# A change to a kernel

A Trainium2 kernel in raw Bass. Each change is traced through the code before it is run; then its result is given, and at the end why.

## The inputs

The reference program's inputs, by name, type and shape:

~~~text
x: float32 [100000, 16]
src: int32 [50000]
dst: int32 [50000]
edge_attr_2: float32 [50000, 2]
edge_attr_8: float32 [50000, 8]
edge_weight: float32 [50000]
node_vec1: float32 [100000, 1]
L0_gnn_weight: float32 [16]
L0_gnn_self_loop_weight: float32 []
L1_gnn_weight: float32 [4, 4, 16, 16]
L2_gnn_ln_g_n: float32 [16]
L2_gnn_ln_b_n: float32 [16]
L2_gnn_We_n: float32 [8, 128]
L2_gnn_be_n: float32 [128]
L2_gnn_Wr_n: float32 [16, 8]
L2_gnn_b_n: float32 [8]
L2_gnn_ln_g_r: float32 [16]
L2_gnn_ln_b_r: float32 [16]
L2_gnn_We_r: float32 [8, 128]
L2_gnn_be_r: float32 [128]
L2_gnn_Wr_r: float32 [16, 8]
L2_gnn_b_r: float32 [8]
L3_gnn_W_msg_tp: float32 [16, 8, 16]
L3_gnn_W_msg_lin: float32 [16, 16]
L3_gnn_W_upd_tp: float32 [16, 16, 16]
L3_gnn_W_upd_lin: float32 [16, 16]
~~~

## The kernel

This version passes the check below. Parts that the changes do not touch are left out, as marked.

~~~python
import concourse.bass as bass
from concourse import mybir
from contextlib import ExitStack
P = 128
N, E, D = 100000, 50000, 16
COLS = 784
NPAD = P * COLS
BC = 14
NB = COLS // BC
BW = BC * D
CH = 112
NCH = COLS // CH
CW = CH * D
PER = CH // BC
FULL = N // COLS
LAST = N - FULL * COLS
WIDE = FULL // 16 * 16
ET = E // P
REST = E - ET * P
EC = 392
VS, GS = 14, 28
NAT = ET + 1
T = 448
G = 8
GROUPS = T // G
RING = 4
ROUNDS = GROUPS // RING
FD, FS = 21, 13
D_EW, D_SRC, D_LO, D_HI, D_REV, D_FWD = 0, 1, 2, 3, 4, 12
S_FWD, S_UV, S_DST, S_LO, S_HI = 0, 8, 10, 11, 12
T2 = 8
A9 = T2 + 1
HALF = 8
ZW = 448
EPS = 1e-5
class Steps:
    def __init__(self, eng, sem):
        self.eng, self.sem, self.base, self.turn, self.per, self.k = eng, sem, 0, 0, 0, 0
    def begin(self, turn, per):
        self.turn, self.per, self.k = turn, per, 0
    def end(self, turns):
        assert self.k == self.per, (self.k, self.per)
        self.base += self.per * turns
        self.begin(0, 0)
    def close(self):
        self.base += self.k
        self.begin(0, 0)
    def did(self, instruction):
        self.k += 1
        instruction.then_inc(self.sem, 1)
    def settle(self):
        self.eng.wait_ge(self.sem, self.turn * self.per + (self.base + self.k))
def build_gnn(nc, x_in, src_in, dst_in, attr2_in, attr8_in, attr8_rev_in, ew_in, w0_in, slw_in, w1_in,
# ... lines 54 to 57 left out
    ALU, ACT, AX = mybir.AluOpType, mybir.ActivationFunctionType, mybir.AxisListType
    NORM_MSG = float((D * T2) ** -0.5)
    NORM_UPD = float((D * D) ** -0.5)
    NORM_LIN = float(D ** -0.5)
    ctx = ExitStack()
    with ctx:
        def sb(name, shape, dt=f32):
            return ctx.enter_context(nc.sbuf_tensor(name, shape, dt))
        def sem(name):
            return ctx.enter_context(nc.semaphore(name))
        table = nc.dram_tensor("table", (NPAD, D), f32)
        rec_by = [nc.dram_tensor("edges_by_dst", (P * T, FD), f32),
                  nc.dram_tensor("edges_by_src", (P * T, FS), f32)]
        scan = [nc.dram_tensor(f"scan{s}", (P, T * BW), f32) for s in range(2)]
# ... lines 72 to 75 left out
        work = sb("work", [P, 9216])
# ... lines 77 to 87 left out
        small = sb("small", [P, 5 * CH])
# ... lines 89 to 94 left out
        w0 = sb("w0", [P, D])
        slw1 = sb("slw1", [P, 1])
        gains = [sb(f"gain{s}", [P, 1]) for s in range(2)]
        shifts = [sb(f"shift{s}", [P, 1]) for s in range(2)]
# ... lines 99 to 103 left out
        wrraw = [sb(f"wrraw{s}", [P, D]) for s in range(2)]
        wuraw = sb("wuraw", [P, D])
        at = 0
        def stage(words, dt=f32):
            nonlocal at
            at += words
            ap = x[:, at - words:at]
            return ap.bitcast(dt) if dt != f32 else ap
        ids = [stage(EC, i32), stage(EC, i32)]
        ew_s = stage(EC)
        a2_s, a8_s, r8_s = stage(EC * 2), stage(EC * T2), stage(EC * T2)
        ki = [stage(EC, i32) for _ in range(6)]
        OH = h[:, 0:NB * EC // 2].bitcast(bf16).rearrange("p (j u) -> p j u", j=NB)
        JG = NB * GS
        before_g, value = work[:, 0:JG], work[:, JG:2 * JG]
        pre = [work[:, 2 * JG:3 * JG], work[:, 3 * JG:4 * JG]]
        wa = 4 * JG
        tiny = [work[:, wa + 64 * i:wa + 64 * i + NB] for i in range(4)]
        tiny_i = work[:, wa + 256:wa + 256 + NB].bitcast(i32)
        posf = [work[:, wa + 320 + 32 * i:wa + 320 + 32 * i + GS] for i in range(2)]
        posi = [work[:, wa + 384 + 32 * i:wa + 384 + 32 * i + GS].bitcast(i32) for i in range(6)]
        first128 = work[:, wa + 600:wa + 600 + P]
        first_col = work[:, wa + 728:wa + 729]
        onesf = work[:, wa + 730:wa + 730 + P]
        zeros = work[:, wa + 860:wa + 860 + ZW]
        iotaT = work[:, wa + 1310:wa + 1310 + T]
        hitT = work[:, wa + 1760:wa + 1760 + T]
        keyb = [work[:, wa + 2210 + 196 * s:wa + 2406 + 196 * s].bitcast(bf16) for s in range(2)]
        at_lo = [work[:, i * 1024:(i + 1) * 1024] for i in range(2)]
        spread = [work[:, 2048 + i * G * BW:2048 + (i + 1) * G * BW] for i in range(2)]
        acc = [work[:, 5632 + i * G * BW:5632 + (i + 1) * G * BW] for i in range(2)]
        tin = [work[:, i * CW:(i + 1) * CW] for i in range(2)]
        sq = [work[:, (2 + i) * CW:(3 + i) * CW] for i in range(2)]
        nat_at = 0
        def late(words):
            nonlocal nat_at
            nat_at += words
            return natD[:, nat_at - words:nat_at]
# ... lines 142 to 152 left out
        W4 = W1
        uA, tA = prod[:, 0:CW], prod[:, 0:CW]
        assert nat_at <= NAT * FD, nat_at
        sq2 = natS[:, 0:CW]
        small2 = natS[:, 4096:4096 + 4 * CH]
        wide = [natS[:, i * 1024:(i + 1) * 1024] for i in range(4)]
        rt = work[:, 0:2 * CW]
        tC, tD = work[:, 2 * CW:3 * CW], work[:, 3 * CW:4 * CW]
        halves = [work[:, 4 * CW + i * 512:4 * CW + (i + 1) * 512] for i in range(4)]
        psK = ctx.enter_context(nc.psum_tensor("psK", [P, 2048], f32))
        psX = ctx.enter_context(nc.psum_tensor("psX", [P, 2048], f32))
        psT = psX[:, 0:512]
        psP = [psX[:, 512:1024], psX[:, 1024:1536]]
        psR = psX[:, 1536:2048]
        raw = [psR[:, 256 + i * P:256 + (i + 1) * P] for i in range(2)]
        psQ = [psX[:, 0:1024], psX[:, 1024:2048]]
        masks = sem("masks")
        cleared = sem("cleared")
        ids_in = sem("ids_in")
        attrs_in = sem("attrs_in")
        small_in = sem("small_in")
        weights = sem("weights")
        x_in_sem = sem("x_in")
        unstaged = sem("unstaged")
        copied = sem("copied")
        zeroed = [sem(f"zeroed{s}") for s in range(2)]
        in_block = sem("in_block")
        counted = sem("counted")
        places = [sem(f"places{s}") for s in range(2)]
        firstT = sem("firstT")
        hits = sem("hits")
        kept = sem("kept")
        placed = [sem(f"placed{s}") for s in range(2)]
        expanded = sem("expanded")
        late_in = sem("late_in")
        w4_psum = sem("w4_psum")
        w4_ready = sem("w4_ready")
        stored = sem("stored")
        dve_step = sem("dve_step")
        names = ("taken", "bandT", "bandS", "prod", "used", "preact", "silu", "hats", "hatsraw",
                 "abs", "lo", "spread", "summed", "run")
        lacks = [("bandT", "bandS", "prod", "used", "preact", "silu", "hats", "hatsraw"),
                 ("taken", "preact", "silu"),
                 ("taken", "preact", "silu", "hats", "hatsraw"),
                 ("taken", "hats", "hatsraw")]
        ed = [{n: sem(f"e{l}_{n}") for n in names if n not in lacks[l]} for l in range(4)]
        gath = [sem(f"gath{k}") for k in range(RING)]
        rec_in = [sem(f"rec{k}") for k in range(RING)]
        run_out = [sem(f"out{p}") for p in range(2)]
        nnames = ("load0", "load1", "mixed", "relu", "took", "center", "square", "varsum", "sdev", "norm",
                  "floor", "center2", "square2", "varsum2", "store")
        lacks = [("load0", "load1", "mixed", "relu", "took", "floor", "center2", "square2", "varsum2"),
                 ("floor", "center2", "square2", "varsum2"), ("mixed", "varsum"),
                 ("mixed", "relu", "floor", "center2", "square2", "varsum2")]
        nd = [{n: sem(f"n{l}_{n}") for n in nnames if n not in lacks[l]} for l in range(4)]
        unames = ("loadA", "totalT", "totalS", "prod", "used", "half", "preact", "silu", "siluT", "siluS",
                  "update", "moved", "resid", "done")
        up = {n: sem(f"u_{n}") for n in unames}
        root_s = {n: sem(f"r_{n}") for n in ("rows", "rowsS", "sums", "added")}
        def v3(ap, f=D):
            return ap.rearrange("p (u f) -> p u f", f=f)
        def node_rows(t):
            return t.ap().rearrange("(p c) f -> p (c f)", p=P)
        def slots(s):
            return rec_by[s].ap().rearrange("(p t) f -> p (t f)", p=P)
        def at_chunk(t, c):
            return t[:, c * CW:(c + 1) * CW]
        FIELDS = [FD, FS]
        ORDER = [0, 1, 0, 1]
        LO, HI, ROW = [D_LO, S_LO], [D_HI, S_HI], [D_SRC, S_DST]
        def field(l, k, f, n=1):
            F = FIELDS[ORDER[l]]
            return v3(rec[k][:, 0:G * F], F)[:, :, f:f + n]
        GATHERED = 16 * G
        PAST_GATHERED = [l * ROUNDS * GATHERED for l in range(4)]
        PAST_REC = [l * ROUNDS * 16 for l in range(4)]
        PAST_OUT = [l * (GROUPS // 2) * 16 for l in range(4)]
        MASKS = 12
        CLEARED = 12
        IDS = 16 * 4
        ATTRS = 16 * 8
        SMALL = 16 * 2
        WEIGHTS = 16 * (2 + 8 * 13)
        LATE = 16 * 9
        NATIVE = 16 * NAT
        BLOCKS = [(0, 2), (2, 2), (4, 2), (6, 1)]
        QUADS = CH // 4
        DEEP = 4
        LAG = DEEP - 1
        def products(q):
            return (wide[q % DEEP].rearrange("p (u k i) -> p u k i", k=D, i=D),
                    halves[q % DEEP].rearrange("p (u k i) -> p u k i", k=D, i=D // 2))
        block = ctx.enter_context(nc.Block())
        @block.sync
        def _(sp):
            def load(o, i, signal):
                sp.dma_start(o, i).then_inc(signal, 16)
            sp.wait_ge(cleared, CLEARED)
            with nc.allow_non_contiguous_dma(reason="the last column of edges and small weights"):
                for t, a in zip(ids, (dst_in, src_in)):
# ... lines 253 to 259 left out
                def empty(s):
                    sp.dma_start(slots(s).rearrange("p (k w) -> p k w", w=ZW),
                                 zeros[:, None, :].to_broadcast([P, FIELDS[s] * T // ZW, ZW]))\
                        .then_inc(zeroed[s], 16)
                empty(0)
                load(w0[:, :], w0_in[None, :].to_broadcast([P, D]), small_in)
                load(slw1[:, :], slw_in[None, :].to_broadcast([P, 1]), small_in)
                sp.wait_ge(unstaged, 1)
                sp.wait_ge(copied, 6)
                for a, b in ((0, WIDE), (WIDE, FULL)):
                    load(x[a:b, :], x_in[a * COLS:b * COLS, :].rearrange("(p c) f -> p (c f)", c=COLS), x_in_sem)
# ... lines 271 to 289 left out
                for l in range(4):
                    s, e = ORDER[l], ed[l]
                    F = FIELDS[s]
                    def fetch(k, g):
                        sp.dma_start(rec[k][:, 0:G * F], slots(s)[:, bass.ds(g * (G * F), G * F)])\
                            .then_inc(rec_in[k], 16)
                    def keep_run(k, g):
                        sp.wait_ge(e["run"], G * g + G)
                        sp.dma_start(scan[l % 2].ap()[:, bass.ds(g * (G * BW), G * BW)], acc[k % 2])\
                            .then_inc(run_out[k % 2], 16)
                    if l < 2:
                        sp.wait_ge(placed[l], NATIVE)
                    for k in range(RING):
                        fetch(k, k)
# ... lines 304 to 307 left out
                    def refill(k, g):
                        sp.wait_ge(e["spread"], g + 1)
                        sp.wait_ge(e["lo"], g + 1)
                        fetch(k, g + RING)
                    refill(0, 0)
                    for k in range(1, RING):
                        refill(k, k)
                        keep_run(k - 1, k - 1)
                    for i in range(0, ROUNDS - 2):
                        for k in range(RING):
                            refill(k, i * RING + (RING + k))
                            keep_run((k - 1) % RING, i * RING + (RING + k - 1))
                    for g in range((ROUNDS - 1) * RING - 1, GROUPS):
                        keep_run(g % RING, g)
                    for p in range(2):
                        sp.wait_ge(run_out[p], PAST_OUT[l] + 16 * (GROUPS // 2))
                    for c in range(NCH):
                        if l < 3:
                            if c >= 2:
                                sp.wait_ge(nd[l + 1]["took"], c - 1)
                            to, signal = tin[c % 2], nd[l + 1][f"load{c % 2}"]
                        else:
                            if c >= 1:
                                sp.wait_ge(up["totalT"], c)
                            to, signal = tA, up["loadA"]
                        for j in range(0, PER):
                            t = sp.value_load(last[s][0:1, bass.ds(j + c * PER, 1)], min_val=0, max_val=T - 1)
                            sp.dma_start(to[:, bass.ds(j * BW, BW)], scan[l % 2].ap()[:, bass.ds(t * BW, BW)])\
                                .then_inc(signal, 16)
        @block.gpsimd
        def _(pool):
            pool.memset(ident[:, :], 0.0).then_inc(masks, 1)
            pool.memset(lower[:, :], 1.0).then_inc(masks, 1)
            pool.memset(rowmask[:, :], 1.0).then_inc(masks, 1)
            pool.memset(padmask[:, :], 1.0).then_inc(masks, 1)
# ... lines 343 to 359 left out
            def place(s):
                F, nat = FIELDS[s], (natD, natS)[s]
                pool.wait_ge(zeroed[s], 16)
                pool.wait_ge(copied, 6)
                for v in range(VS):
                    pool.wait_ge(places[s], v + 1)
                    for u in range(v * GS, min(v * GS + GS, NAT)):
                        n = REST if u == ET else P
                        pool.indirect_dma_start(
                            out=rec_by[s].ap(), out_offset=bass.IndirectOffsetOnAxis(ap=pos[s][0:n, u:u + 1], axis=0),
                            in_=nat[0:n, u * F:(u + 1) * F], in_offset=None).then_inc(placed[s], 16)
            place(0)
            for l in range(4):
# ... lines 373 to 375 left out
                def gather(k, i, first=False):
                    pool.wait_ge(rec_in[k], i * 16 + (PAST_REC[l] + 16))
                    if not first:
                        pool.wait_ge(used, i * RING + (k - RING + 1))
                    for u in range(G):
                        pool.indirect_dma_start(
                            out=rows[k][:, u * D:(u + 1) * D], out_offset=None, in_=table.ap(),
                            in_offset=bass.IndirectOffsetOnAxis(
                                ap=rec[k][:, u * F + f:u * F + f + 1].bitcast(i32), axis=0))\
                            .then_inc(gath[k], 16)
                pool.wait_ge(nd[l]["store"], 16 * NCH)
                for k in range(RING):
                    gather(k, 0, True)
# ... lines 389 to 393 left out
            def finish(c):
                xs = x[:, bass.ds(c * CW, CW)]
                pool.wait_ge(up["moved"], c + 1)
                pool.wait_ge(up["resid"], c + 1)
                nc.gpsimd.tensor_tensor(xs, xs, tC, ALU.add).then_inc(up["done"], 1)
            def update(c, first):
                xs = x[:, bass.ds(c * CW, CW)]
                for q in range(QUADS):
                    if q == 14 and not first:
                        finish(c - 1)
                    if q == 21:
                        nc.gpsimd.tensor_tensor(xs, xs, h[:, bass.ds(c * CW, CW)], ALU.add).then_inc(up["resid"], 1)
                    w, hf = products(q)
                    pool.wait_ge(up["used"], c * QUADS + (q + 1))
                    nc.gpsimd.tensor_tensor(hf, w[:, :, :, 0:8], w[:, :, :, 8:16], ALU.add).then_inc(up["half"], 1)
# ... lines 409 to 412 left out
        def _(pe):
            pe.wait_ge(masks, MASKS)
            def count(s):
# ... lines 416 to 425 left out
                pe.wait_ge(places[s], VS)
                nc.tensor.transpose(psK[:, 0:P], first128, ident[:, :]).then_inc(firstT, 1)
                pe.wait_ge(hits, s + 1)
                nc.tensor.matmul(psK[:, 512:512 + T], onesf, hitT, start=True, stop=True).then_inc(firstT, 1)
            count(0)
            count(1)
            pe.wait_ge(kept, 2)
            for l in range(4):
# ... lines 434 to 445 left out
                def sums(i, k, half, first=False):
# ... lines 447 to 451 left out
                    if not first:
                        pe.wait_ge(e["run"], q * G + (4 * half + 4 - G))
                    for t in range(4 * half, 4 * half + 4):
                        o = t // 2 * 512 + t % 2 * BW
# ... lines 456 to 458 left out
                def product(i, k, m, first):
                    g = i * RING + k
                    s, w = parts[m]
                    if m >= 2 or not first:
                        pe.wait_ge(e["used"], g * n + (m - 1))
                    nc.tensor.matmul(psP[m % 2][:, 0:w.shape[1]], featT[:, s * P:(s + 1) * P], w,
                                     start=True, stop=True).then_inc(e["prod"], 1)
                def root_rows(i, k):
                    pe.wait_ge(root_s["rows"], i * RING + (k + 1))
                    for b in range(BLOCKS[k][1]):
                        nc.tensor.transpose(psT[:, 256 + b * P:256 + (b + 1) * P], rootH[:, b * P:(b + 1) * P],
                                            ident[:, :])
                def root_products(i, k, first):
                    g = i * RING + k
                    pe.wait_ge(root_s["rowsS"], g + 1)
                    if not first:
                        pe.wait_ge(root_s["added"], g)
                    for b in range(BLOCKS[k][1]):
                        for s in range(2):
                            kk = nc.tensor.matmul(psR[:, b * P:(b + 1) * P],
                                                  rootT[:, (2 * s + b) * P:(2 * s + b + 1) * P],
                                                  Wroot[s], start=s == 0, stop=s == 1)
                    kk.then_inc(root_s["sums"], 1)
# ... lines 482 to 512 left out
            def sum_rows(c):
                pe.wait_ge(up["loadA"], c * (16 * PER) + 16 * PER)
                for b in range(CW // P):
                    k = nc.tensor.transpose(psK[:, b * P:(b + 1) * P], tA[:, b * P:(b + 1) * P], ident[:, :])
                k.then_inc(up["totalT"], 1)
            def silu_rows(c):
                pe.wait_ge(up["silu"], 2 * c + 2)
                for b in range(CW // P):
                    k = nc.tensor.transpose(psK[:, b * P:(b + 1) * P], tC[:, b * P:(b + 1) * P], ident[:, :])
                k.then_inc(up["siluT"], 1)
            def step_update(c):
                pe.wait_ge(up["siluS"], c + 1)
                for b in range(CW // P):
                    k = nc.tensor.matmul(psK[:, b * P:(b + 1) * P], rt[:, CW + b * P:CW + (b + 1) * P], Wfin,
                                         start=True, stop=True)
                k.then_inc(up["update"], 1)
            def step(c, first, last_one):
                for q in range(QUADS):
# ... lines 531 to 537 left out
                    if q == 15 and not last_one:
                        if not first:
                            pe.wait_ge(up["moved"], c)
                        else:
                            pe.wait_ge(up["totalS"], 2)
                        sum_rows(c + 1)
# ... lines 544 to 552 left out
            for c in range(1, NCH - 1):
                step(c, False, False)
            step(NCH - 1, False, True)
            silu_rows(NCH - 1)
            step_update(NCH - 1)
        @block.scalar
        def _(act):
            S = nc.scalar
            act.wait_ge(attrs_in, ATTRS)
            nd_, ns_ = v3(natD[:, :], FD), v3(natS[:, :], FS)
            S.activation(nd_[:, :, D_REV:D_REV + T2], v3(r8_s, T2)[:, 0:NAT, :], ACT.Copy).then_inc(copied, 1)
            S.activation(nd_[:, :, D_FWD + 1:D_FWD + A9], v3(a8_s, T2)[:, 0:NAT, :], ACT.Copy).then_inc(copied, 1)
            S.activation(nd_[:, :, D_EW], ew_s[:, 0:NAT], ACT.Copy).then_inc(copied, 1)
            S.activation(ns_[:, :, S_FWD:S_FWD + T2], v3(a8_s, T2)[:, 0:NAT, :], ACT.Copy).then_inc(copied, 1)
            S.activation(ns_[:, :, S_UV:S_UV + 2], v3(a2_s, 2)[:, 0:NAT, :], ACT.Copy).then_inc(copied, 1)
            sdevs = [small[:, 2 * CH:3 * CH], small[:, 3 * CH:4 * CH]]
            var = small[:, CH:2 * CH]
            total2, sdev2 = small2[:, 2 * CH:3 * CH], small2[:, 3 * CH:4 * CH]
            def square(n, c, which=""):
                act.wait_ge(n["center" + which], c + 1)
                S.activation(sq2 if which else sq[c % 2], at_chunk(h, c), ACT.Square).then_inc(n["square" + which], 1)
            def root(n, c):
                act.wait_ge(n["varsum"], c + 1)
                S.activation(sdevs[c % 2], var, ACT.Sqrt, bias=eps[:, :], scale=1.0 / D).then_inc(n["sdev"], 1)
            def store(n, c):
                act.wait_ge(n["norm"], c + 1)
                act.dma_start(at_chunk(node_rows(table), c), at_chunk(h, c)).then_inc(n["store"], 16)
            def nodes(l):
                n = nd[l]
                def relu(c):
                    act.wait_ge(n["mixed"], c + 1)
                    S.activation(tin[c % 2], tin[c % 2], ACT.Relu).then_inc(n["relu"], 1)
                if l == 2:
                    def root2(c):
                        act.wait_ge(n["varsum2"], c + 1)
                        S.activation(sdev2, total2, ACT.Sqrt).then_inc(n["sdev"], 1)
                    for c in range(NCH + 2):
                        if c >= 2:
                            root2(c - 2)
                        if c < NCH:
                            square(n, c)
                            if c:
                                act.wait_ge(n["center2"], c)
                            S.activation(uA, at_chunk(h, c), ACT.Relu).then_inc(n["relu"], 1)
                        if 1 <= c <= NCH:
                            square(n, c - 1, "2")
                        if c >= 2:
                            store(n, c - 2)
                    return
                if l == 1:
                    relu(0)
                for c in range(NCH + 1):
                    if l == 1 and c + 1 < NCH:
                        relu(c + 1)
                    if c:
                        root(n, c - 1)
                    if c < NCH:
                        square(n, c)
                    if c:
                        store(n, c - 1)
            def edges(l):
                e = ed[l]
                def hat_factors(i, k):
                    hv = hats[k % 2][:, :].rearrange("p (u c n) -> p u c n", c=2, n=4)
                    for m in range(4):
                        a = S.activation(hv[:, :, :, m], field(l, k, S_UV, 2), ACT.Abs, scale=1.5,
                                         bias=hatb[:, m:m + 1])
                    a.then_inc(e["hatsraw"], 1)
                    act.wait_ge(e["hatsraw"], i * RING + (k + 1))
                    S.activation(hats[k % 2][:, :], hats[k % 2][:, :], ACT.Relu, scale=-1.0, bias=one[:, :])\
                        .then_inc(e["hats"], 1)
                def partition_of(i, k, started):
                    par = k % 2
                    if started:
                        act.wait_ge(e["summed"], i * (RING * G) + (k - 1) * G)
                    for t in range(G):
                        a = S.activation(at_lo[par][:, t * P:(t + 1) * P], iota1[:, :], ACT.Abs,
                                         bias=field(l, k, LO[ORDER[l]])[:, t, :])
                    a.then_inc(e["abs"], 1)
                    act.wait_ge(e["abs"], i * RING + (k + 1))
                    S.activation(at_lo[par], at_lo[par], ACT.Relu, scale=-1.0, bias=one[:, :]).then_inc(e["lo"], 1)
                def root_rows(i, k):
                    o, nb = BLOCKS[k]
                    S.activation(rootH[:, 0:nb * P], h[:, bass.ds(i * (7 * P) + o * P, nb * P)], ACT.Copy)\
                        .then_inc(root_s["rows"], 1)
                def features(i, k):
                    act.wait_ge(e["bandT"], i * RING + (k + 1))
                    ps = psT[:, (k % 2) * P:(k % 2 + 1) * P]
                    if l == 2:
# ... lines 642 to 655 left out
                def group(i, k, started=True):
                    if l == 2 and k == 0:
                        root_rows(i, k)
                    if l:
                        features(i, k)
                    act.wait_ge(rec_in[k], i * 16 + (PAST_REC[l] + 16))
                    if l == 1:
                        hat_factors(i, k)
                    partition_of(i, k, started)
                    if l == 3:
                        act.wait_ge(e["preact"], i * RING + (k + 1))
                        S.activation(raw[k % 2], basis, ACT.Silu, scale=NORM_MSG).then_inc(e["silu"], 1)
                for k in range(RING):
                    group(0, k, k >= 2)
# ... lines 670 to 672 left out
            def expand():
                act.wait_ge(weights, WEIGHTS)
                for v in range(8):
                    m = rowmask[:, v:v + 1]
# ... lines 677 to 694 left out
            HW = CW // 2
            def copy_sums(c, half):
                S.activation(rt[:, half * HW:(half + 1) * HW], psK[:, half * HW:(half + 1) * HW], ACT.Copy)\
                    .then_inc(up["totalS"], 1)
            def silu(c, half):
                act.wait_ge(up["preact"], 2 * c + (half + 1))
                S.activation(tC[:, half * HW:(half + 1) * HW], tD[:, half * HW:(half + 1) * HW], ACT.Silu,
                             scale=NORM_UPD).then_inc(up["silu"], 1)
            def move(c, last_one=False):
                act.wait_ge(up["siluT"], c + 1)
                S.activation(rt[:, CW:2 * CW], psK[:, 0:CW], ACT.Copy).then_inc(up["siluS"], 1)
                if last_one:
                    return
                act.wait_ge(up["update"], c + 1)
                S.activation(tC, psK[:, 0:CW], ACT.Copy, scale=NORM_LIN).then_inc(up["moved"], 1)
            def store_out(c):
                for a, b in ((0, WIDE), (WIDE, FULL)):
                    act.dma_start(out[a * COLS:b * COLS, :].rearrange("(p c) f -> p (c f)", c=COLS)
                                  [:, bass.ds(c * CW, CW)], x[a:b, bass.ds(c * CW, CW)]).then_inc(stored, 16)
            def step(c, first, last_one):
                if not first:
                    silu(c - 1, 1)
                    move(c - 1)
                if not last_one:
                    act.wait_ge(up["totalT"], c + 2)
                    copy_sums(c + 1, 0)
                if not first:
                    act.wait_ge(up["done"], c)
                silu(c, 0)
                if not first:
                    store_out(c - 1)
                if not last_one:
                    act.wait_ge(up["prod"], c * QUADS + QUADS)
                    copy_sums(c + 1, 1)
            act.wait_ge(up["totalT"], 1)
            copy_sums(0, 0)
            copy_sums(0, 1)
# ... lines 732 to 736 left out
            move(NCH - 1, True)
            act.wait_ge(up["done"], NCH)
            store_out(NCH - 1)
            act.dma_start(out[FULL * COLS:N, :].rearrange("(p c) f -> p (c f)", p=1),
                          x[FULL:FULL + 1, 0:LAST * D]).then_inc(stored, 16)
            act.wait_ge(stored, 16 * (2 * NCH + 1))
        @block.vector
        def _(dve):
            V = nc.vector
            own = Steps(dve, dve_step)
            def clear(t, value=0.0):
                V.memset(t, value).then_inc(cleared, 1)
            for t in ids:
                clear(t[:, ET:EC].bitcast(f32))
# ... lines 751 to 764 left out
            def bc(ap, f=D):
                return ap[:, :, None].to_broadcast([P, ap.shape[1], f])
# ... lines 767 to 788 left out
            def sort(s):
# ... lines 790 to 792 left out
                V.tensor_tensor(OH[:, :, ET:EC], OH[:, :, ET:EC],
                                padmask[:, None, :].to_broadcast([P, NB, 2]), ALU.mult).then_inc(in_block, 1)
                A, B, C, I = tiny
                E4 = before_g.rearrange("p (b j g) -> p b j g", b=4, g=GS)
                all4 = psX[:, :].rearrange("p (b c) -> p b c", c=512)[:, :, 0:392]\
                    .rearrange("p b (j g) -> p b j g", g=GS)
                def b4(t):
                    return t.rearrange("p (b j) -> p b j", b=4)
# ... lines 801 to 809 left out
                a, b = C, I
                for m in (1, 2, 4, 8, 16, 32):
                    own.did(V.tensor_tensor(b[:, m:NB], a[:, m:NB], a[:, 0:NB - m], ALU.add))
                    own.did(V.tensor_copy(b[:, 0:m], a[:, 0:m]))
                    own.settle()
                    a, b = b, (A if b is I else I)
                own.did(V.tensor_scalar(last[s][:, :], a, -1.0, None, ALU.add))
                own.did(V.tensor_tensor(first128[:, 0:NB], a, C, ALU.subtract))
                own.settle()
                own.did(V.tensor_scalar(E4[:, :, :, 0], b4(first128[:, 0:NB]), 128.0, None, ALU.mult))
                own.settle()
                for g in range(1, GS):
                    own.did(V.tensor_tensor(E4[:, :, :, g], E4[:, :, :, g - 1], all4[:, :, :, g - 1], ALU.add))
                    own.settle()
                dve.wait_ge(counted, 2 * s + 2)
                own.did(V.tensor_tensor(pre[0].rearrange("p (b c) -> p b c", b=4),
                                        before_g.rearrange("p (b c) -> p b c", b=4),
                                        psK[:, :].rearrange("p (b c) -> p b c", c=512)[:, :, 0:392], ALU.add))
                own.settle()
                for v in range(VS):
                    hit = OH[:, :, v * GS:(v + 1) * GS]
                    now, nxt = v3(pre[v % 2], GS), v3(pre[(v + 1) % 2], GS)
                    own.did(V.tensor_tensor(v3(value, GS), hit, now, ALU.mult))
                    if v < VS - 1:
                        own.did(V.tensor_tensor(nxt, hit, now, ALU.add))
                    own.settle()
                    with nc.allow_low_precision(reason="one whole number below 2**24 and zeros"):
                        own.did(V.tensor_reduce(posi[0], value.rearrange("p (j g) -> p g j", g=GS), AX.X, ALU.add))
                    own.settle()
                    own.did(V.tensor_scalar(posi[1], posi[0], 127, None, ALU.bitwise_and))
                    own.did(V.tensor_scalar(posi[2], posi[0], 7, None, ALU.arith_shift_right))
                    own.settle()
                    V.scalar_tensor_tensor(pos[s][:, v * GS:(v + 1) * GS], posi[1], float(T), posi[2],
                                           ALU.mult, ALU.add).then_inc(places[s], 1)
                dve.wait_ge(masks, MASKS)
                dve.wait_ge(firstT, 2 * s + 1)
                own.did(V.tensor_copy(first_col, psK[:, 0:1]))
                own.settle()
                V.tensor_scalar(hitT, iotaT, first_col, None, ALU.is_equal).then_inc(hits, 1)
                dve.wait_ge(firstT, 2 * s + 2)
                V.tensor_scalar(keep[s][:, :], psK[:, 512:512 + T], -1.0, 1.0, ALU.mult, ALU.add).then_inc(kept, 1)
            means = [small[:, 0:CH], small[:, 4 * CH:5 * CH]]
            var, sdevs = small[:, CH:2 * CH], [small[:, 2 * CH:3 * CH], small[:, 3 * CH:4 * CH]]
            mean2, floor2, total2, sdev2 = [small2[:, i * CH:(i + 1) * CH] for i in range(4)]
            def load_wait(n, c):
                dve.wait_ge(n[f"load{c % 2}"], 16 * PER * (c // 2 + 1))
            def mean_of(t, m):
                own.did(V.tensor_reduce(m, v3(t), AX.X, ALU.add))
            def center(t, m, c, done):
                V.scalar_tensor_tensor(v3(at_chunk(h, c)), bc(m), -1.0 / D, v3(t), ALU.mult, ALU.add).then_inc(done, 1)
            def nodes(l):
                n = nd[l]
                if l == 2:
                    return nodes_twice(n)
                def mix(c):
                    load_wait(n, c)
                    V.scalar_tensor_tensor(tin[c % 2], at_chunk(h, c), slw1[:, :], tin[c % 2], ALU.mult, ALU.add)\
                        .then_inc(n["mixed"], 1)
                if l == 0:
                    dve.wait_ge(x_in_sem, 16 * 4)
                if l == 1:
                    mix(0)
                for c in range(NCH + 1):
                    if c < NCH:
                        xs = at_chunk(x, c)
                        if l == 1:
                            if c + 1 < NCH:
                                mix(c + 1)
                            dve.wait_ge(n["relu"], c + 1)
                            V.scalar_tensor_tensor(xs, tin[c % 2], 1.0, xs, ALU.min, ALU.add).then_inc(n["took"], 1)
                            dve.wait_ge(n["took"], c + 1)
                        if l == 3:
                            load_wait(n, c)
                            V.tensor_tensor(xs, xs, tin[c % 2], ALU.add).then_inc(n["took"], 1)
                            dve.wait_ge(n["took"], c + 1)
                        mean_of(xs, means[c % 2])
                    if c:
                        dve.wait_ge(n["square"], c)
                        V.tensor_reduce(var, v3(sq[(c - 1) % 2]), AX.X, ALU.add).then_inc(n["varsum"], 1)
                    if c < NCH:
                        own.settle()
                        center(xs, means[c % 2], c, n["center"])
                    if c:
                        sdev, hs = sdevs[(c - 1) % 2], at_chunk(h, c - 1)
                        dve.wait_ge(n["sdev"], c)
                        own.did(V.reciprocal(sdev, sdev))
                        own.settle()
                        V.scalar_tensor_tensor(v3(hs), v3(hs), 0.0, bc(sdev), ALU.max, ALU.mult).then_inc(n["norm"], 1)
                own.close()
            def nodes_twice(n):
                for c in range(NCH + 2):
                    if c < NCH:
                        xs = at_chunk(x, c)
                        load_wait(n, c)
                        V.tensor_tensor(xs, xs, tin[c % 2], ALU.add).then_inc(n["took"], 1)
                        dve.wait_ge(n["took"], c + 1)
                        mean_of(xs, means[c % 2])
                    if c >= 2:
                        dve.wait_ge(n["square2"], c - 1)
                        own.did(V.tensor_reduce(var, v3(sq2), AX.X, ALU.add))
                    if c < NCH or c >= 2:
                        own.settle()
                    if c >= 2:
                        V.scalar_tensor_tensor(total2, var, 1.0 / D, floor2, ALU.mult, ALU.add)\
                            .then_inc(n["varsum2"], 1)
                    if c < NCH:
                        center(xs, means[c % 2], c, n["center"])
                    if 1 <= c <= NCH:
                        dve.wait_ge(n["square"], c)
                        if c >= 2:
                            dve.wait_ge(n["varsum2"], c - 1)
                        own.did(V.tensor_reduce(var, v3(sq[(c - 1) % 2]), AX.X, ALU.add))
                        dve.wait_ge(n["relu"], c)
                        own.did(V.tensor_reduce(mean2, v3(uA), AX.X, ALU.add))
                        own.settle()
                        V.tensor_scalar(floor2, var, EPS / D, EPS * EPS, ALU.mult, ALU.add).then_inc(n["floor"], 1)
                        dve.wait_ge(n["floor"], c)
                        center(uA, mean2, c - 1, n["center2"])
                    if c >= 2:
                        hs = at_chunk(h, c - 2)
                        dve.wait_ge(n["sdev"], c - 1)
                        own.did(V.reciprocal(sdev2, sdev2))
                        own.settle()
                        V.tensor_tensor(v3(hs), v3(hs), bc(sdev2), ALU.mult).then_inc(n["norm"], 1)
                own.close()
            STEPS = [2, 3, 3, 1]
            def edges(l):
                s, e = ORDER[l], ed[l]
                def columns(i, k):
                    dve.wait_ge(rec_in[k], i * 16 + (PAST_REC[l] + 16))
                    own.did(V.tensor_tensor(v3(at_hi[k % 2][:, :], BC), iota14[:, None, :].to_broadcast([P, G, BC]),
                                            field(l, k, HI[s]).to_broadcast([P, G, BC]), ALU.is_equal))
                def spread_out(k):
                    par = k % 2
                    V.tensor_tensor(spread[par].rearrange("p (u c f) -> p u c f", c=BC, f=D),
                                    v3(at_hi[par][:, :], BC)[:, :, :, None].to_broadcast([P, G, BC, D]),
                                    v3(raw[par])[:, :, None, :].to_broadcast([P, G, BC, D]), ALU.mult)\
                        .then_inc(e["spread"], 1)
                def run(i, k, first=False, second=False):
                    q = i * RING + (k - 1)
                    par = (k - 1) % 2
                    for t in range(G):
# ... lines 952 to 955 left out
                        if t or not first:
                            dve.wait_ge(e["run"], q * G + t)
                        o = t // 2 * 512 + t % 2 * BW
                        was = acc[par][:, (t - 1) * BW:t * BW] if t else acc[1 - par][:, (G - 1) * BW:G * BW]
                        V.scalar_tensor_tensor(acc[par][:, t * BW:(t + 1) * BW], was,
                                               keep[s][:, bass.ds(q * G + t, 1)], psK[:, o:o + BW],
                                               ALU.mult, ALU.add).then_inc(e["run"], 1)
                def messages(i, k):
                    g = i * RING + k
                    par = k % 2
                    if l == 0:
                        dve.wait_ge(gath[k], i * GATHERED + (PAST_GATHERED[l] + GATHERED))
                        V.tensor_tensor(v3(raw[par]), v3(rows[k][:, :]),
                                        field(l, k, D_EW).to_broadcast([P, G, D]), ALU.mult).then_inc(e["taken"], 1)
                        columns(i, k)
                        dve.wait_ge(e["taken"], g + 1)
                        own.did(V.tensor_tensor(v3(raw[par]), v3(raw[par]),
                                                w0[:, None, :].to_broadcast([P, G, D]), ALU.mult))
                    elif l == 1:
# ... lines 975 to 981 left out
                        for m in range(4):
                            dve.wait_ge(e["prod"], g * 4 + (m + 1))
                            V.tensor_tensor(prod[:, m * 512:(m + 1) * 512].rearrange("p (u o k) -> p u o k", o=D, k=D),
                                            psP[m % 2].rearrange("p (u o k) -> p u o k", o=D, k=D),
                                            v3(basis)[:, 2 * m:2 * m + 2, None, :].to_broadcast([P, 2, D, D]),
                                            ALU.mult).then_inc(e["used"], 1)
                        dve.wait_ge(e["used"], g * 4 + 4)
                        own.did(V.tensor_reduce(v3(raw[par]), prod.rearrange("p (u o k) -> p u o k", o=D, k=D),
                                                AX.X, ALU.add))
                    elif l == 2:
                        columns(i, k)
                        for m in range(4):
# ... lines 994 to 996 left out
                            V.tensor_tensor(prod[:, m * 288:(m + 1) * 288]
                                            .rearrange("p (u o t) -> p u o t", o=HALF, t=A9),
                                            psP[m % 2][:, 0:288].rearrange("p (u o t) -> p u o t", o=HALF, t=A9),
                                            at.to_broadcast([P, 4, HALF, A9]), ALU.mult).then_inc(e["used"], 1)
                        dve.wait_ge(e["used"], g * 4 + 4)
                        dve.wait_ge(root_s["sums"], g + 1)
# ... lines 1003 to 1006 left out
                    else:
                        columns(i, k)
                        for m in range(2):
                            dve.wait_ge(e["prod"], g * 2 + (m + 1))
                            V.tensor_tensor(prod[:, m * 512:(m + 1) * 512].rearrange("p (u h j) -> p u h j", h=D, j=T2),
                                            psP[m % 2].rearrange("p (u h j) -> p u h j", h=D, j=T2),
                                            field(l, k, S_FWD, T2)[:, 4 * m:4 * m + 4, None, :]
                                            .to_broadcast([P, 4, D, T2]), ALU.mult).then_inc(e["used"], 1)
                        dve.wait_ge(e["used"], g * 2 + 2)
                        V.tensor_reduce(v3(basis), prod[:, 0:1024].rearrange("p (u h j) -> p u h j", h=D, j=T2),
# ... lines 1017 to 1031 left out
                def root(i, k):
                    o, nb = BLOCKS[k]
                    w = nb * P
                    xs = x[:, bass.ds(i * (7 * P) + o * P, w)]
                    g1 = i * RING + (k + 1)
                    dve.wait_ge(root_s["sums"], g1)
                    V.tensor_tensor(xs, xs, psR[:, 0:w], ALU.add).then_inc(root_s["added"], 1)
                    dve.wait_ge(root_s["added"], g1)
                    V.tensor_tensor(v3(xs), v3(xs), bias16[:, None, :].to_broadcast([P, nb * 8, D]), ALU.add)
# ... lines 1041 to 1077 left out
            def halved(c, q):
                dve.wait_ge(up["half"], c * QUADS + (q + 1))
                k = V.tensor_reduce(v3(tD[:, 64 * q:64 * q + 64]), products(q)[1], AX.X, ALU.add)
                if (q + 1) % (QUADS // 2) == 0:
                    k.then_inc(up["preact"], 1)
            def update(c, first):
                for q in range(QUADS):
                    dve.wait_ge(up["prod"], c * QUADS + (q + 1))
                    V.tensor_tensor(products(q)[0], psQ[q % 2].rearrange("p (u k i) -> p u k i", k=D, i=D),
                                    v3(h[:, bass.ds(c * CW + 64 * q, 64)])[:, :, None, :].to_broadcast([P, 4, D, D]),
                                    ALU.mult).then_inc(up["used"], 1)
                    if q >= LAG:
                        if q == LAG and not first:
# ... lines 1091 to 1103 left out
            xs = x[:, (NCH - 1) * CW:]
            V.scalar_tensor_tensor(xs, psK[:, 0:CW], NORM_LIN, xs, ALU.mult, ALU.add).then_inc(up["done"], 1)
_INS = ["x", "src", "dst", "edge_attr_2", "edge_attr_8", "edge_attr_8_reversed", "edge_weight", "L0_gnn_weight",
        "L0_gnn_self_loop_weight", "L1_gnn_weight", "L2_gnn_ln_g_n", "L2_gnn_ln_b_n", "L2_gnn_We_n",
# ... lines 1108 to 1110 left out
def kernel(**inputs):
# ... lines 1112 to 1118 left out
    for name in _INS:
# ... lines 1120 to 1122 left out
        args.append(nc.dram_tensor(f"in_{name}_dram", a.shape, _mybir.dt.from_np(a.dtype), kind="ExternalInput").ap())
    out = nc.dram_tensor("out_0_dram", (N, D), _mybir.dt.float32, kind="ExternalOutput").ap()
# ... lines 1125 to 1128 left out
~~~

## The check

Each version is built for the chip and then run in the instruction-level simulator with its race detector on. The run must end, and the outputs must be finite and agree with the reference within bounds. A version can fail by a data race, a semaphore race, a deadlock, NaN or inf, wrong values, a read of memory that it has not written, or a refusal by the build. The simulator fills memory that was never written with NaN and refuses most reads of bytes that still belong to an earlier tile.

## Change 1, to the kernel above

~~~diff
--- before.py
+++ after.py
@@ -116,7 +116,6 @@
         OH = h[:, 0:NB * EC // 2].bitcast(bf16).rearrange("p (j u) -> p j u", j=NB)
         JG = NB * GS
         before_g, value = work[:, 0:JG], work[:, JG:2 * JG]
-        pre = [work[:, 2 * JG:3 * JG], work[:, 3 * JG:4 * JG]]
         wa = 4 * JG
         tiny = [work[:, wa + 64 * i:wa + 64 * i + NB] for i in range(4)]
         tiny_i = work[:, wa + 256:wa + 256 + NB].bitcast(i32)
@@ -166,6 +165,10 @@
         psR = psX[:, 1536:2048]
         raw = [psR[:, 256 + i * P:256 + (i + 1) * P] for i in range(2)]
         psQ = [psX[:, 0:1024], psX[:, 1024:2048]]
+        pre = [ps[:, :].rearrange("p (b c) -> p b c", c=512)[:, :, 0:392] for ps in (psX, psK)]
+        mixb = [psK[:, 0:CW], psX[:, 0:CW]]
+        means = [psK[:, CW + i * CH:CW + (i + 1) * CH] for i in range(2)]
+        sdevs = [psX[:, CW + i * CH:CW + (i + 1) * CH] for i in range(2)]
         masks = sem("masks")
         cleared = sem("cleared")
         ids_in = sem("ids_in")
@@ -199,11 +202,11 @@
         gath = [sem(f"gath{k}") for k in range(RING)]
         rec_in = [sem(f"rec{k}") for k in range(RING)]
         run_out = [sem(f"out{p}") for p in range(2)]
-        nnames = ("load0", "load1", "mixed", "relu", "took", "center", "square", "varsum", "sdev", "norm",
+        nnames = ("load0", "load1", "scaled", "mixed", "relu", "took", "center", "square", "varsum", "sdev", "norm",
                   "floor", "center2", "square2", "varsum2", "store")
-        lacks = [("load0", "load1", "mixed", "relu", "took", "floor", "center2", "square2", "varsum2"),
-                 ("floor", "center2", "square2", "varsum2"), ("mixed", "varsum"),
-                 ("mixed", "relu", "floor", "center2", "square2", "varsum2")]
+        lacks = [("load0", "load1", "scaled", "mixed", "relu", "took", "floor", "center2", "square2", "varsum2"),
+                 ("floor", "center2", "square2", "varsum2"), ("scaled", "mixed", "varsum"),
+                 ("scaled", "mixed", "relu", "floor", "center2", "square2", "varsum2")]
         nd = [{n: sem(f"n{l}_{n}") for n in nnames if n not in lacks[l]} for l in range(4)]
         unames = ("loadA", "totalT", "totalS", "prod", "used", "half", "preact", "silu", "siluT", "siluS",
                   "update", "moved", "resid", "done")
@@ -324,7 +327,7 @@
                     for c in range(NCH):
                         if l < 3:
                             if c >= 2:
-                                sp.wait_ge(nd[l + 1]["took"], c - 1)
+                                sp.wait_ge(nd[l + 1]["took" if l else "mixed"], c - 1)
                             to, signal = tin[c % 2], nd[l + 1][f"load{c % 2}"]
                         else:
                             if c >= 1:
@@ -565,7 +568,6 @@
             S.activation(nd_[:, :, D_EW], ew_s[:, 0:NAT], ACT.Copy).then_inc(copied, 1)
             S.activation(ns_[:, :, S_FWD:S_FWD + T2], v3(a8_s, T2)[:, 0:NAT, :], ACT.Copy).then_inc(copied, 1)
             S.activation(ns_[:, :, S_UV:S_UV + 2], v3(a2_s, 2)[:, 0:NAT, :], ACT.Copy).then_inc(copied, 1)
-            sdevs = [small[:, 2 * CH:3 * CH], small[:, 3 * CH:4 * CH]]
             var = small[:, CH:2 * CH]
             total2, sdev2 = small2[:, 2 * CH:3 * CH], small2[:, 3 * CH:4 * CH]
             def square(n, c, which=""):
@@ -579,9 +581,13 @@
                 act.dma_start(at_chunk(node_rows(table), c), at_chunk(h, c)).then_inc(n["store"], 16)
             def nodes(l):
                 n = nd[l]
+                def scaled(c):
+                    if c >= 2:
+                        act.wait_ge(n["took"], c - 1)
+                    S.activation(mixb[c % 2], at_chunk(h, c), ACT.Copy, scale=slw1[:, :]).then_inc(n["scaled"], 1)
                 def relu(c):
                     act.wait_ge(n["mixed"], c + 1)
-                    S.activation(tin[c % 2], tin[c % 2], ACT.Relu).then_inc(n["relu"], 1)
+                    S.activation(mixb[c % 2], mixb[c % 2], ACT.Relu).then_inc(n["relu"], 1)
                 if l == 2:
                     def root2(c):
                         act.wait_ge(n["varsum2"], c + 1)
@@ -600,10 +606,15 @@
                             store(n, c - 2)
                     return
                 if l == 1:
+                    act.wait_ge(ed[0]["run"], GROUPS * G)
+                    scaled(0)
+                    scaled(1)
                     relu(0)
                 for c in range(NCH + 1):
                     if l == 1 and c + 1 < NCH:
                         relu(c + 1)
+                    if l == 1 and c + 2 < NCH:
+                        scaled(c + 2)
                     if c:
                         root(n, c - 1)
                     if c < NCH:
@@ -822,14 +833,14 @@
                     own.did(V.tensor_tensor(E4[:, :, :, g], E4[:, :, :, g - 1], all4[:, :, :, g - 1], ALU.add))
                     own.settle()
                 dve.wait_ge(counted, 2 * s + 2)
-                own.did(V.tensor_tensor(pre[0].rearrange("p (b c) -> p b c", b=4),
+                own.did(V.tensor_tensor(pre[0],
                                         before_g.rearrange("p (b c) -> p b c", b=4),
-                                        psK[:, :].rearrange("p (b c) -> p b c", c=512)[:, :, 0:392], ALU.add))
+                                        pre[1], ALU.add))
                 own.settle()
                 for v in range(VS):
-                    hit = OH[:, :, v * GS:(v + 1) * GS]
-                    now, nxt = v3(pre[v % 2], GS), v3(pre[(v + 1) % 2], GS)
-                    own.did(V.tensor_tensor(v3(value, GS), hit, now, ALU.mult))
+                    hit = OH[:, :, v * GS:(v + 1) * GS].rearrange("p (b j) g -> p b j g", b=4)
+                    now, nxt = [pre[(v + i) % 2].rearrange("p b (j g) -> p b j g", g=GS) for i in range(2)]
+                    own.did(V.tensor_tensor(value.rearrange("p (b j g) -> p b j g", b=4, g=GS), hit, now, ALU.mult))
                     if v < VS - 1:
                         own.did(V.tensor_tensor(nxt, hit, now, ALU.add))
                     own.settle()
@@ -848,8 +859,7 @@
                 V.tensor_scalar(hitT, iotaT, first_col, None, ALU.is_equal).then_inc(hits, 1)
                 dve.wait_ge(firstT, 2 * s + 2)
                 V.tensor_scalar(keep[s][:, :], psK[:, 512:512 + T], -1.0, 1.0, ALU.mult, ALU.add).then_inc(kept, 1)
-            means = [small[:, 0:CH], small[:, 4 * CH:5 * CH]]
-            var, sdevs = small[:, CH:2 * CH], [small[:, 2 * CH:3 * CH], small[:, 3 * CH:4 * CH]]
+            var = small[:, CH:2 * CH]
             mean2, floor2, total2, sdev2 = [small2[:, i * CH:(i + 1) * CH] for i in range(4)]
             def load_wait(n, c):
                 dve.wait_ge(n[f"load{c % 2}"], 16 * PER * (c // 2 + 1))
@@ -863,8 +873,8 @@
                     return nodes_twice(n)
                 def mix(c):
                     load_wait(n, c)
-                    V.scalar_tensor_tensor(tin[c % 2], at_chunk(h, c), slw1[:, :], tin[c % 2], ALU.mult, ALU.add)\
-                        .then_inc(n["mixed"], 1)
+                    dve.wait_ge(n["scaled"], c + 1)
+                    V.tensor_tensor(mixb[c % 2], mixb[c % 2], tin[c % 2], ALU.add).then_inc(n["mixed"], 1)
                 if l == 0:
                     dve.wait_ge(x_in_sem, 16 * 4)
                 if l == 1:
@@ -876,7 +886,8 @@
                             if c + 1 < NCH:
                                 mix(c + 1)
                             dve.wait_ge(n["relu"], c + 1)
-                            V.scalar_tensor_tensor(xs, tin[c % 2], 1.0, xs, ALU.min, ALU.add).then_inc(n["took"], 1)
+                            V.scalar_tensor_tensor(xs, mixb[c % 2], 1.0, xs, ALU.min, ALU.add)\
+                                .then_inc(n["took"], 1)
                             dve.wait_ge(n["took"], c + 1)
                         if l == 3:
                             load_wait(n, c)
~~~

### Trace

**Step 1. The hunks in order.**
- `pre` leaves SBUF `work` and becomes `[psX view, psK view]`, columns 0:392 of each of 4 banks.
- New `mixb = [psK[:, 0:CW], psX[:, 0:CW]]`, with `means` in psK and `sdevs` in psX from column CW.
- New semaphore `scaled`, kept only for `nd[1]`.
- The sync engine's tin reload for layer 1 waits on `mixed` instead of `took`.
- ACT drops its SBUF `sdevs`. New `scaled(c)` writes `mixb[c % 2]`, and `relu` works in place on `mixb`.
- ACT `nodes(1)` gets a wait on `ed[0]["run"]` and the `scaled` calls.
- `sort` uses 4-D views of `pre`, `hit` and `value`.
- DVE drops SBUF `means` and `sdevs`. `mix` adds `tin` to `mixb`, and `took` reads `mixb`.

**Step 2. Geometry.** CW = 112·16 = 1792 words. A bank is 512 fp32, so `psK[:, 0:1792]` covers banks 0, 1, 2 and half of bank 3 (1536:1792). `means` are psK 1792:1904 and 1904:2016, both in psK bank 3. `sdevs` are the same columns of psX, in psX bank 3. Everything ends at 2016, under 2048. No bytes overlap, but banks are shared.

**Step 3. Does `sort` stay correct with `pre` in PSUM?** NB = 56, so b=4 gives j=14, and 14·28 = 392, which matches. `value` is contiguous in (b j g), the same order as (j g), so the reduce sees the same layout. `pre[0]` overwrites the psX counts, whose last read is `all4[:, :, :, g - 1]` at g = 27, settled beforehand. The write follows `dve.wait_ge(counted, 2 * s + 2)`. The count matmuls are partly left out. At v = 13 `now` is pre[1] = psK, and its read is settled before `places` reaches 14. The PE transpose into psK waits `places[s], VS`, and that orders it after the read.

**Step 4. Two PSUM inputs in one VectorE instruction?** The Trainium skill's PSUM page allows only one tensor input from PSUM.
- First add: `before_g` is SBUF, `pre[1]` is PSUM.
- `hit` is SBUF (h), `now` is PSUM.
- `mix`: `mixb` is PSUM, `tin` is SBUF.
- `took`: `mixb` and `xs`.
- `center`: `bc(m)` is PSUM, `xs` is SBUF.
- `norm`: `hs` is SBUF, `bc(sdev)` is PSUM.

Each has one, and the new PSUM writes are fp32. Legal.

**Step 5. Counts and deadlock in layer 1.** ACT runs scaled(0), scaled(1), then relu(0), which waits mixed ≥ 1. DVE mix(0) waits load0 and scaled ≥ 1. DVE c=0 runs mix(1) with scaled ≥ 2, then waits relu ≥ 1 and issues took to 1. ACT c=0 runs relu(1) with mixed ≥ 2, then scaled(2) with took ≥ 1. At c=3, DVE mix(4) needs scaled ≥ 5. ACT gives that in its trip c=2, after took ≥ 3, which DVE gave in its own trip c=2. At c=5 and c=6 `c + 2 < NCH` is false, and scaled ends at 7, as needed by mix(6). No cycle.

**Step 6. The tin reload.** `wait_ge(nd[1]["mixed"], c - 1)` for c=2 needs mix(0) finished. Only mix reads tin in layer 1, since `took` now reads mixb. The reload is safe. The h chunk read by scaled(c) is overwritten by center(c), which comes after mixed(c), which waited for scaled(c). That order is closed too.

**Step 7. Entering layer 1.** ACT waits `ed[0]["run"], GROUPS * G` = 448, the last read of psK in edges(0). DVE's reads of raw in psX precede that run in its FIFO. `slw1` was loaded under `small_in`. The wait that covers it is not printed, so nothing is claimed there.

**Step 8. Sdevs in psX bank 3, layers 0 and 3.** ACT root(c) waits varsum ≥ c+1. DVE issues that reduce after norm(c-1), the last reader of the other sdev. The skill describes VectorE as strict FIFO, so that read is over. DVE then touches only psK `means` and SBUF until `dve.wait_ge(n["sdev"], c)`. Different banks, so layers 0 and 3 close. Layer 2 uses only `means`, from DVE.

**Step 9. Can ACT's `mixb` share a bank with DVE's `means` at one time in layer 1?** First trip, c=0. DVE issues `took`, waits `dve.wait_ge(n["took"], c + 1)` = 1, then `mean_of(xs, means[0])`, writing psK 1792:1904 in bank 3. ACT, after relu(1) on psX, runs scaled(2). It waits `act.wait_ge(n["took"], c - 1)` = 1, the same value, then writes `mixb[0]` = psK 0:1792, bank 3 included. The next wait DVE has on scaled(2) is `n["scaled"], 3` in mix(2), one trip later. ACT has no wait on the mean before scaled(2). Nothing orders the two.

**Step 10. Do they overlap in time?** Both can start once took reaches 1. The ScalarE page gives 0.833 ns per element, so scaled(2) reaches column 1536 about 1.3 µs into its stream and ends near 1.5 µs. The reduction reads 1792 elements at 1×, about 1.9 µs, and writes its 112 results into psK bank 3 along the way. The windows coincide unless relu(1) delays ACT. In that case center(0), which reads `means[0]` in psK bank 3 with no wait on ACT's scaled(2), can meet it.

**Step 11. Other trips.** c=1: relu(2) runs in place on psK after mixed ≥ 3, while DVE runs took(1) on psX and then mean_of(1) into psK bank 3. That pair is unordered too. c=2 and c=4 repeat step 9 with scaled(4) and scaled(6). c=3 and c=5 repeat the pair of c=1, with relu(4) and relu(6) against means[1]. For odd c, scaled(c+2) is on psX, and DVE's means accesses are on psK, so that one is clean.

**Step 12. Does byte disjointness excuse it?** The PSUM page says two engines on one bank × quadrant at once raise `PSUM_COLLISION`, even at disjoint columns and for reads against reads, and that a colliding ScalarE or VectorE write is mostly dropped. All 128 partitions are used, so all four quadrants are shared. The printed code elsewhere keeps engines apart by bank: `sums` works in halves of two banks, and messages in layer 2 wait `root_s["sums"]`.

**Step 13. Weighing.** `sort`, the counts, operand legality and the reload close. One fault remains: ACT's `scaled(2)` on psK bank 3 against DVE's `mean_of` and `center` on `means[0]`, repeated by relu on even chunks. It is met first in layer 1, chunk 0. The values themselves would be right if only bytes counted, so the forecast is a PSUM bank conflict, with some doubt left about how strictly the detector treats disjoint columns.

Verdict before the run: it fails with a data race (chance of passing: 22 in 100).

### Result

The version failed with a data race.

~~~text
PsumBankConflict: PSUM bank conflict (core 0): Activation WRITE(psK) and the earlier DVE WRITE(psK) both use PSUM bank 3, partitions 0-31, and nothing orders them: the earlier instruction is DVE instruction #1132 and engine Activation is only synchronized with DVE instructions through #1131.
Prior Instruction I-25638 : DVE TensorReduce wait:S[n1_took]>=1 out=[dt.float32@psK_set+1792:[[2048, 128], [1, 112]]] in=[dt.float32@x_set:[[12544, 128], [16, 112], [1, 16]]] op=AluOpType.add axis=AxisListType.X  update:S[dve_step]++1
Current Instruction I-20136 : ACT Activation wait:S[n1_took]>=1 out=[dt.float32@psK_set:[[2048, 128], [1, 1792]]] in=[dt.float32@h_set+3584:[[12544, 128], [1, 1792]], 0, dt.float32@slw1_set:[[1, 128], [1, 1]], 0] func=ActivationFunctionType.Copy  update:S[n1_scaled]++1
~~~

## Trying a fix

Step 9 found it: DVE #1132 is `mean_of` writing `means[0]` at psK+1792, the Activation write is `scaled(2)`, and both wait only for `n1_took` >= 1. Returning `means` to its still-free slices of `small` also mends the `relu` and `center` cases in steps 10 and 11.

~~~diff
--- before.py
+++ after.py
@@ -168,5 +168,5 @@
         pre = [ps[:, :].rearrange("p (b c) -> p b c", c=512)[:, :, 0:392] for ps in (psX, psK)]
         mixb = [psK[:, 0:CW], psX[:, 0:CW]]
-        means = [psK[:, CW + i * CH:CW + (i + 1) * CH] for i in range(2)]
+        means = [small[:, 0:CH], small[:, 4 * CH:5 * CH]]
         sdevs = [psX[:, CW + i * CH:CW + (i + 1) * CH] for i in range(2)]
         masks = sem("masks")
~~~

With `means` in SBUF, DVE touches psK in layer 1 only through `mixb`, ordered by `scaled`, `mixed`, `relu` and `took`. In psX, `root` follows `varsum`, DVE waits for `sdev`, and `store` waits for `norm` before ACT's next trip. No count or allocation changes, and `var` keeps its separate slice. The main doubt is left-out PSUM work, likely around `w4_psum`, that could meet `mixb` or `sdevs`; it weighs moderately. Chance of passing: 85 in 100.

The patched version passed the check.

The passing run confirms that bank 3 of psK is no longer shared without order; the patched version was not run on a chip. The patch cures the fault and adds no wait. It gives up one part of the change, `means` in PSUM. The forecast's "DVE touches psK in layer 1 only through `mixb`" holds for the node phase alone, since `run` in `edges(1)` reads `psK[:, o:o + BW]`.

## Why change 1 failed

The deciding rule is on the Trainium skill's PSUM page: two engines on one bank and quadrant must be ordered, whatever the columns. In the passing kernel `means` lay in SBUF `small`, where that rule does not apply, and the layer 1 mix worked in `tin`, in SBUF too.

By the PSUM page a chip would be harmed if the accesses overlap: `PSUM_COLLISION`, with ScalarE or VectorE writes mostly dropped. Not run on a chip.

The trace in hindsight. The forecast of the trace was right. Step 9 decided it by naming the exact pair, and step 12 supplied the bank rule.

The result settles the doubt in step 13 about disjoint columns: the checker objects to them. The time overlap in step 10 stays an estimate, not run on a chip. Step 7 rested partly on left-out lines, for the place of the `raw` reads before `run` and for the `slw1` wait. Step 3 left the count matmuls open. The further pairs of step 11, such as `relu(2)` against `mean_of` in chunk 1, are absent from the patched version, since its `means` are outside psK. Its `sdevs` stay in bank 3 of psX beside `mixb[1]`, and the check accepts the order that `varsum`, `sdev` and `norm` give there.

To carry over. When a change moves small per-chunk statistics from SBUF into spare PSUM columns, list every other engine's access to that bank in the same 32-partition quadrants, and check that semaphores, directly or through a chain, order each pair even where the columns are disjoint. One semaphore value that releases both engines does not by itself order either against the other.
